# A change to a kernel

A Trainium2 kernel in Tile for eight cores. Each change is traced through the code before it is run; then its result is given, and at the end why.

## The inputs

From the reference program:

~~~python
kernel_name = 'mk_seq_postln_d1_jaxref_r8_1ad984'
~~~

The reference program's inputs, by name, type and shape, before any split over the cores:

~~~text
L0_attn_x: bfloat16 [8, 512, 256]
L0_attn_Wq: bfloat16 [256, 256]
L0_attn_Wk: bfloat16 [64, 256]
L0_attn_Wv: bfloat16 [64, 256]
L0_attn_Wo: bfloat16 [256, 256]
L0_ffn_w_gate: bfloat16 [256, 1024]
L0_ffn_w_up: bfloat16 [256, 1024]
L0_ffn_w_down: bfloat16 [1024, 256]
~~~

## The kernel

This version passes the check below.

~~~python
import numpy as np
import ml_dtypes
import concourse.bass as bass
import concourse.tile as tile
from concourse import mybir
BF = mybir.dt.bfloat16
F32 = mybir.dt.float32
A = mybir.AluOpType
F = mybir.ActivationFunctionType
SCALE = 8.0 ** -0.5
EPS = 1e-5
S, D, H, G = 512, 256, 32, 8
SETS = [(0, 0), (0, 1), (0, 2), (1, 0), (1, 1), (1, 2), (2, 0), (2, 1)]
BLOCKS = [(0, 128), (128, 128), (256, 128), (384, 128)]
def input_shard_spec():
    return {"L0_attn_x": (("core_a", "core_b", "hbm"), None, None)}
def _consts():
    ident = np.eye(128, dtype=np.float32)
    pq = np.zeros((128, 256), np.float32)
    for i in range(3):
        for r in range(4):
            for d in range(8):
                rho, col = 32 * i + 8 * r + d, 32 * r + 8 * i + d
                pq[rho, col] = 1.0
                e, sgn = (d - 4, 1.0) if d >= 4 else (d + 4, -1.0)
                pq[32 * i + 8 * r + e, 128 + col] = sgn
    pkv = np.zeros((128, 192), np.float32)
    for g in range(G):
        for d in range(8):
            c = 8 * g + d
            pkv[c, c] = 1.0
            e, sgn = (d - 4, 1.0) if d >= 4 else (d + 4, -1.0)
            pkv[8 * g + e, 64 + c] = sgn
            pkv[64 + c, 128 + c] = 1.0
    sel = np.zeros((128, 8, 128), np.float32)
    ones = np.zeros((128, 24), np.float32)
    par_of = (np.arange(128) // 32) % 2
    ones[:, 16] = par_of == 0
    ones[:, 17] = par_of == 1
    for s, (t, i) in enumerate(SETS):
        for r in range(4):
            for d in range(8):
                sel[8 * s + d, s, 32 * r + 8 * i + d] = 1.0
                sel[64 + 8 * s + d, s, 32 * r + 8 * i + d] = 1.0
            ones[32 * r + 24 + i, 2 * s + r % 2] = 1.0
            ones[32 * r + 27 + i, 2 * s + r % 2] = 1.0
    inv = 1.0 / 10000.0 ** (np.arange(0, 8, 2, dtype=np.float32) / 8)
    fr = np.einsum("i,j->ij", np.arange(S, dtype=np.float32), inv.astype(np.float32))
    emb = np.concatenate([fr, fr], -1)
    cos = np.tile(np.cos(emb).T, (16, 1))
    sin = np.tile(np.sin(emb).T, (16, 1))
    kcs = np.concatenate([cos[:64], sin[64:]], 0)
    return ident, pq, pkv, ones, cos, sin, kcs, sel
def kernel(tc, ins, outs):
    nc = tc.nc
    out = outs[0]
    x = ins["L0_attn_x"]
    ident, pq, pkv, ones, cos, sin, kcs, sel = _consts()
    bf = ml_dtypes.bfloat16
    cat = lambda *ps: np.ascontiguousarray(np.concatenate(ps, 1))
    c_a = nc.inline_tensor(cat(ident, pkv).astype(bf), name="c_a")
    c_b = nc.inline_tensor(cat(kcs).astype(bf), name="c_b")
    c_c = nc.inline_tensor(cat(pq, cos[:, :128], sin[:, :128], sel[:, 0, :]).astype(bf), name="c_c")
    c_d = nc.inline_tensor(cat(cos[:, 128:], sin[:, 128:]).astype(bf), name="c_d")
    c_e = nc.inline_tensor(np.ascontiguousarray(sel[:, 1:].reshape(128, 896)).astype(bf), name="c_e")
    c_f = nc.inline_tensor(np.ascontiguousarray(ones), name="c_f")
    import contextlib
    with contextlib.ExitStack() as es:
        cp = es.enter_context(tc.tile_pool(name="const", bufs=1))
        wp = es.enter_context(tc.tile_pool(name="work", bufs=2))
        pp = es.enter_context(tc.tile_pool(name="probs", bufs=4))
        psS = es.enter_context(tc.tile_pool(name="psS", bufs=2, space=bass.MemoryType.PSUM))
        psM = es.enter_context(tc.tile_pool(name="psM", bufs=2, space=bass.MemoryType.PSUM))
        psF = es.enter_context(tc.tile_pool(name="psF", bufs=1, space=bass.MemoryType.PSUM))
        es.enter_context(tc.manual_schedule(engines={mybir.EngineType.PE, mybir.EngineType.Activation, mybir.EngineType.DVE, mybir.EngineType.Pool}))
        ca = cp.tile([128, 320], BF, name="ca")
        kcst = cp.tile([128, S], BF, name="kcst")
        cc_ = cp.tile([128, 640], BF, name="cc_")
        trig = cp.tile([128, 2, 384], BF, name="trig")
        selt = cp.tile([128, 7, 128], BF, name="selt")
        onesf = cp.tile([128, 24], F32, name="onesf")
        xs = cp.tile([128, 4, D], BF, name="xs")
        wq = cp.tile([96, 3, D], BF, name="wq")
        wkv = cp.tile([128, D], BF, name="wkv")
        wo = cp.tile([128, 2, D], BF, name="wo")
        wg = cp.tile([128, 2, 1024], BF, name="wg")
        wu = cp.tile([128, 2, 1024], BF, name="wu")
        wd = cp.tile([128, 2, 4, D], BF, name="wd")
        xv = x[0, :, :].rearrange("(t p) d -> p t d", p=128)
        nc.scalar.dma_start(out=ca[:], in_=c_a[:, :])
        nc.sync.dma_start(out=wkv[:64, :], in_=ins["L0_attn_Wk"][:, :])
        nc.sync.dma_start(out=wkv[64:, :], in_=ins["L0_attn_Wv"][:, :])
        nc.scalar.dma_start(out=xs[:, 0:2, :], in_=xv[:, 0:2, :])
        nc.sync.dma_start(out=xs[:, 2:4, :], in_=xv[:, 2:4, :])
        nc.scalar.dma_start(out=kcst[:], in_=c_b[:, :])
        nc.sync.dma_start(out=wq[:, 0:2, :], in_=ins["L0_attn_Wq"][0:192, :].rearrange("(t p) d -> p t d", p=96))
        nc.sync.dma_start(out=cc_[:], in_=c_c[:, :])
        nc.sync.dma_start(out=onesf[:], in_=c_f[:, :])
        nc.sync.dma_start(out=wq[:64, 2, :], in_=ins["L0_attn_Wq"][192:256, :])
        nc.sync.dma_start(out=selt[:], in_=c_e[:, :].rearrange("p (a s) -> p a s", a=7))
        nc.sync.dma_start(out=trig[:], in_=c_d[:, :].rearrange("p (a s) -> p a s", a=2))
        nc.sync.dma_start(out=wo[:], in_=ins["L0_attn_Wo"][:, :].rearrange("(t p) d -> p t d", p=128))
        nc.sync.dma_start(out=wg[:], in_=ins["L0_ffn_w_gate"][:, :].rearrange("(t p) i -> p t i", p=128))
        nc.sync.dma_start(out=wu[:], in_=ins["L0_ffn_w_up"][:, :].rearrange("(t p) i -> p t i", p=128))
        nc.sync.dma_start(out=wd[:], in_=ins["L0_ffn_w_down"][:, :].rearrange("(h j r) n -> j h r n", h=2, r=4))
        idt = ca[:, 0:128]
        pkvt = ca[:, 128:320]
        pqt = cc_[:, 0:256]
        trig0 = cc_[:, 256:512].rearrange("p (a s) -> p a s", a=2)
        sel0 = cc_[:, 512:640]
        zero = cp.tile([128, 512], BF, name="zero")
        nc.vector.memset(zero[:], 0.0)
        mhalf = cp.tile([128, 1], F32, name="mhalf")
        nc.gpsimd.memset(mhalf[:], -0.5)
        xT = cp.tile([128, 2, S], BF, name="xT")
        wqT = cp.tile([128, 3, 2, 256], BF, name="wqT")
        wkvT = cp.tile([128, 2, 192], BF, name="wkvT")
        woT = cp.tile([128, 2, D], BF, name="woT")
        QT = cp.tile([128, 3, S], BF, name="QT")
        KR = cp.tile([128, S], BF, name="KR")
        KF = cp.tile([128, 8, S], BF, name="KF")
        KP = [[cp.tile([128, S], BF, name="KP%d_%d" % (i, j)) for j in range(2)] for i in range(8)]
        V = cp.tile([128, 4, G, 9], BF, name="V")
        nc.gpsimd.memset(V[:, :, :, 8:9], 1.0)
        work = [0.0]
        def mm(o_, l_, r_, start, stop):
            nc.tensor.matmul(o_, l_, r_, start=start, stop=stop)
            n = 1
            for k in r_.shape[1:]:
                n *= k
            work[0] += n * l_.shape[0] / 128.0
        def tr(o_, i_, id_):
            nc.tensor.transpose(o_, i_, id_)
            work[0] += i_.shape[1] * i_.shape[0] / 128.0
        def warm(dst, n):
            nc.tensor.matmul(dst, zero[:, 0:128], zero[:, 0:n], start=True, stop=True)
            work[0] += n
        du = psF.tile([128, 512], F32, name="du", tag="u")
        for _ in range(6):
            warm(du[:], 512)
        pkw = psF.tile([128, 2, 192], F32, name="pkw", tag="g")
        for kt in range(2):
            mm(pkw[:, kt, :], wkv[:, kt * 128:(kt + 1) * 128], pkvt, True, True)
        nc.vector.tensor_copy(wkvT[:], pkw[:])
        pt = [psM.tile([128, 2, 256], BF, name="ptx", tag="om") for _ in range(2)]
        for hf in range(2):
            for tt in range(2):
                for kt in range(2):
                    tr(pt[hf][:, kt, tt * 128:(tt + 1) * 128], xs[:, 2 * hf + tt, kt * 128:(kt + 1) * 128], idt)
        nc.vector.tensor_copy(xT[:, :, 0:256], pt[0][:])
        nc.scalar.copy(xT[:, :, 256:512], pt[1][:])
        scA = psS.tile([128, 1024], F32, name="sc")
        scB = psS.tile([128, 1024], F32, name="sc")
        def wq_t(t, dst):
            n = 96 if t < 2 else 64
            for kt in range(2):
                mm(dst[:, kt * 256:(kt + 1) * 256], wq[:n, t, kt * 128:(kt + 1) * 128], pqt[:n, :], True, True)
        def q_mm(t, c0, cn, da, dr):
            for o_, lo in ((da, 0), (dr, 128)):
                for kt in range(2):
                    mm(o_, wqT[:, t, kt, lo:lo + 128], xT[:, kt, c0:c0 + cn], kt == 0, kt == 1)
        def q_rope(dst, pa, pr, shape, cos_, sin_):
            ta = wp.tile([128, 384], BF, name="ta")
            tb = wp.tile([128, 384], BF, name="tb")
            n = 1
            for k in shape:
                n *= k
            va, vb = ta[:, 0:n], tb[:, 0:n]
            if len(shape) == 2:
                va, vb = (v.rearrange("p (t q) -> p t q", t=shape[0]) for v in (va, vb))
            nc.vector.tensor_tensor(va, pa, cos_, op=A.mult)
            nc.vector.tensor_tensor(vb, pr, sin_, op=A.mult)
            nc.vector.tensor_tensor(dst, va, vb, op=A.add)
        pka = psF.tile([128, 512], F32, name="pka", tag="g")
        for hf in range(2):
            for kt in range(2):
                mm(pka[:, hf * 256:(hf + 1) * 256], wkvT[:, kt, 0:128], xT[:, kt, hf * 256:(hf + 1) * 256], kt == 0, kt == 1)
        for hf in range(2):
            cs = slice(hf * 256, (hf + 1) * 256)
            nc.vector.tensor_tensor(KR[:, cs], pka[:, cs], kcst[:, cs], op=A.mult)
        wq_t(0, scA[:, 0:512])
        nc.scalar.copy(wqT[:, 0].rearrange("p k c -> p (k c)"), scA[:, 0:512])
        wq_t(1, scA[:, 512:1024])
        nc.scalar.copy(wqT[:, 1].rearrange("p k c -> p (k c)"), scA[:, 512:1024])
        pk = psF.tile([128, 512], F32, name="pk", tag="u")
        mm(pk[:], sel0, KR[:], True, True)
        q_mm(0, 0, 128, scB[:, 0:128], scB[:, 128:256])
        wq_t(2, scB[:, 512:1024])
        nc.scalar.activation(KP[0][0][:], pk[:], F.Identity, scale=onesf[:, 16:17], bias=onesf[:, 0:1])
        q_rope(QT[:, 0, 0:128], scB[:, 0:128], scB[:, 128:256], (128,), trig0[:, 0, :], trig0[:, 1, :])
        nc.scalar.copy(wqT[:, 2].rearrange("p k c -> p (k c)"), scB[:, 512:1024])
        nc.vector.tensor_scalar(KP[0][1][:], pk[:], onesf[:, 17:18], onesf[:, 1:2], op0=A.mult, op1=A.add)
        def setup_rest():
            def kp_set(s, tag, engs):
                pk = (psM if tag == "om" else psF).tile([128, 512], F32, name="pk", tag=tag)
                mm(pk[:], selt[:, s - 1, :], KR[:], True, True)
                nc.vector.tensor_copy(KF[:, s, :], pk[:])
                for par in range(2):
                    engs[par].tensor_scalar(KP[s][par][:], KF[:, s, :], onesf[:, 16 + par:17 + par], onesf[:, 2 * s + par:2 * s + par + 1], op0=A.mult, op1=A.add)
            kp_set(1, "u", (nc.vector, nc.vector))
            pv = psM.tile([128, 4, 64], F32, name="pv", tag="om")
            for kt in range(4):
                for k2 in range(2):
                    mm(pv[:, kt, :], xT[:, k2, kt * 128:(kt + 1) * 128], wkvT[:, k2, 128:192], k2 == 0, k2 == 1)
            nc.vector.tensor_copy(V[:, :, :, 0:8], pv[:].rearrange("p k (g d) -> p k g d", g=G))
            yield
            kp_set(2, "om", (nc.vector, nc.gpsimd))
            yield
            kp_set(3, "om", (nc.gpsimd, nc.gpsimd))
            yield
            pa = psF.tile([128, 2, 128], F32, name="pa", tag="g")
            pr = psF.tile([128, 2, 128], F32, name="pr", tag="u")
            for t in (1, 2):
                q_mm(t, 0, 128, pa[:, t - 1, :], pr[:, t - 1, :])
            q_rope(QT[:, 1:3, 0:128], pa[:], pr[:], (2, 128), *(trig0[:, k:k + 1, :].to_broadcast([128, 2, 128]) for k in range(2)))
            yield
            tag = ["g", "u"]
            def rest_q(t):
                pa = psF.tile([128, 384], F32, name="pa", tag="g")
                pr = psF.tile([128, 384], F32, name="pr", tag="u")
                q_mm(t, 128, 384, pa[:], pr[:])
                q_rope(QT[:, t, 128:512], pa[:], pr[:], (384,), trig[:, 0, :], trig[:, 1, :])
            for step in (4, 5, "q0", 6, "q1", 7, "q2"):
                if isinstance(step, int):
                    kp_set(step, "om", (nc.gpsimd, nc.gpsimd))
                else:
                    rest_q(int(step[1]))
                yield
            pt = psM.tile([128, 2, D], BF, name="pto", tag="om")
            for kt in range(2):
                for ot in range(2):
                    tr(pt[:, kt, ot * 128:(ot + 1) * 128], wo[:, ot, kt * 128:(kt + 1) * 128], idt)
            nc.vector.tensor_copy(woT[:], pt[:])
        def scores_exp(b0, bn, heads, pad):
            nh = len(heads)
            sc = psS.tile([128, 1024], F32, name="sc")
            scv = sc[:].rearrange("p (h k q) -> p h k q", h=nh, k=4)
            half = nh // 2
            if pad > 0:
                warm(sc[:, 0:pad], pad)
            for kt in range(4):
                for j in range(half):
                    for jj in (j, j + half):
                        s, r = divmod(heads[jj], 4)
                        p = 64 * (r // 2)
                        mm(scv[:, jj, kt, :], KP[s][r % 2][p:p + 64, kt * 128:(kt + 1) * 128],
                           QT[p:p + 64, SETS[s][0], b0:b0 + bn], True, True)
            pr = pp.tile([128, 1024], BF, name="pr")
            nc.scalar.activation(pr[:], sc[:], F.Exp, scale=SCALE)
            return pr[:].rearrange("p (h k q) -> p h k q", h=nh, k=4)
        def av(o, pr, heads, bn):
            for j, h in enumerate(heads):
                for kt in range(4):
                    mm(o[:bn, h, :], pr[:, j, kt, :], V[:, kt, h // 4, :], kt == 0, kt == 3)
        def layernorm(dst, y, bn):
            st = wp.tile([128, 6], F32, name="st")
            mv = wp.tile([128, 2], F32, name="mv")
            ve = wp.tile([128, 1], F32, name="ve")
            rs = wp.tile([128, 1], F32, name="rs")
            nc.vector.bn_stats(st[:bn, :], y)
            nc.vector.bn_aggr(mv[:bn, :], st[:bn, :])
            nc.vector.tensor_scalar(ve[:bn, :], mv[:bn, 1:2], EPS, None, op0=A.add)
            nc.gpsimd.tensor_tensor(rs[:bn, :], ve[:bn, :], mhalf[:bn, :], op=A.pow)
            nc.vector.tensor_scalar(dst, y, mv[:bn, 0:1], rs[:bn, :], op0=A.subtract, op1=A.mult)
        ffn_done = [0]
        def post(bi, o):
            b0, bn = BLOCKS[bi]
            last = bi == len(BLOCKS) - 1
            def gap(n=1):
                for _ in range(n):
                    yield
            rd = wp.tile([128, H], F32, name="rd")
            on = wp.tile([128, H, 8], BF, name="on")
            nc.vector.reciprocal(rd[:bn, :], o[:bn, :, 8])
            nc.vector.tensor_tensor(on[:bn], o[:bn, :, 0:8], rd[:bn, :].unsqueeze(2).to_broadcast([bn, H, 8]), op=A.mult)
            yield from gap(3)
            onf = on[:].rearrange("p h d -> p (h d)")
            pt = psM.tile([128, 2, 128], BF, name="pt2", tag="om")
            for kt in range(2):
                tr(pt[:, kt, :bn], onf[:bn, kt * 128:(kt + 1) * 128], idt[:bn, :bn])
            oT = wp.tile([128, 2, 128], BF, name="oT")
            nc.vector.tensor_copy(oT[:, :, :bn], pt[:, :, :bn])
            yield from gap()
            pw = psM.tile([128, D], F32, name="pwo", tag="om")
            for kt in range(2):
                mm(pw[:bn, :], oT[:, kt, :bn], woT[:, kt, :], kt == 0, kt == 1)
            y = wp.tile([128, D], F32, name="y")
            tt, p0 = divmod(b0, 128)
            nc.vector.tensor_tensor(y[:bn, :], pw[:bn, :], xs[p0:p0 + bn, tt, :], op=A.add)
            x1 = wp.tile([128, D], BF, name="x1", bufs=3)
            layernorm(x1[:bn, :], y[:bn, :], bn)
            yield from gap(3)
            pt = psM.tile([128, 2, 128], BF, name="pt3", tag="om")
            for kt in range(2):
                tr(pt[:, kt, :bn], x1[:bn, kt * 128:(kt + 1) * 128], idt[:bn, :bn])
            x1T = wp.tile([128, 2, 128], BF, name="x1T")
            nc.vector.tensor_copy(x1T[:, :, :bn], pt[:, :, :bn])
            yield from gap()
            hs = []
            def up_half(pool_tile, w, hf, r0):
                for r in (r0, r0 + 1):
                    for kt in range(2):
                        mm(pool_tile[:, r, :bn], w[:, kt, bass.ds(hf * 512 + r, 128, step=4)], x1T[:, kt, :bn], kt == 0, kt == 1)
            while ffn_done[0] < bi:
                yield
            for hf in range(2):
                pg = psF.tile([128, 4, 128], F32, name="pg", tag="g")
                up_half(pg, wg, hf, 0)
                yield from gap()
                up_half(pg, wg, hf, 2)
                yield from gap()
                th = wp.tile([128, 4, 128], F32, name="th")
                nc.scalar.activation(th[:, :, :bn], pg[:, :, :bn], F.Tanh, scale=0.5)
                pu = psF.tile([128, 4, 128], F32, name="pu", tag="u")
                up_half(pu, wu, hf, 0)
                yield from gap()
                up_half(pu, wu, hf, 2)
                g1 = wp.tile([128, 4, 128], F32, name="g1")
                h = wp.tile([128, 4, 128], F32, name="h")
                nc.vector.scalar_tensor_tensor(g1[:, :, :bn], th[:, :, :bn], 1.0, pg[:, :, :bn], op0=A.add, op1=A.mult)
                nc.vector.tensor_tensor(h[:, :, :bn], g1[:, :, :bn], pu[:, :, :bn], op=A.mult)
                yield from gap()
                a = wp.tile([128, 4, 128], F32, name="a")
                nc.vector.tensor_scalar(a[:, :, :bn].bitcast(mybir.dt.int32), h[:, :, :bn].bitcast(mybir.dt.int32), 0x7FFFFFFF, None, op0=A.bitwise_and)
                mx = wp.tile([128, 2, 128], F32, name="mx")
                mn = wp.tile([128, 2, 128], F32, name="mn")
                av_ = a[:].rearrange("p (u v) q -> p u v q", v=2)
                nc.vector.tensor_tensor(mx[:, :, :bn], av_[:, :, 0, :bn], av_[:, :, 1, :bn], op=A.max)
                nc.vector.tensor_tensor(mn[:, :, :bn], av_[:, :, 0, :bn], av_[:, :, 1, :bn], op=A.min)
                lo = wp.tile([128, 128], F32, name="lo")
                hi = wp.tile([128, 128], F32, name="hi")
                th2 = wp.tile([128, 128], F32, name="th2")
                nc.vector.tensor_tensor(lo[:, :bn], mx[:, 0, :bn], mx[:, 1, :bn], op=A.min)
                nc.vector.tensor_tensor(hi[:, :bn], mn[:, 0, :bn], mn[:, 1, :bn], op=A.max)
                nc.vector.tensor_tensor(th2[:, :bn], lo[:, :bn], hi[:, :bn], op=A.max)
                mk = wp.tile([128, 4, 128], BF, name="mk")
                nc.vector.tensor_tensor(mk[:, :, :bn], a[:, :, :bn], th2[:, :bn].unsqueeze(1).to_broadcast([128, 4, bn]), op=A.is_ge)
                hh = wp.tile([128, 4, 128], BF, name="hh", tag="hh", bufs=3)
                nc.gpsimd.tensor_tensor(hh[:, :, :bn], mk[:, :, :bn], h[:, :, :bn], op=A.mult)
                hs.append(hh)
            yield from gap(4)
            pd = psF.tile([128, D], F32, name="pd", tag="g")
            for hf in range(2):
                for r in range(4):
                    mm(pd[:bn, :], hs[hf][:, r, :bn], wd[:, hf, r, :], hf == 0 and r == 0, hf == 1 and r == 3)
                    if r % 2:
                        yield from gap()
            ffn_done[0] += 1
            y2 = wp.tile([128, D], F32, name="y2")
            nc.vector.scalar_tensor_tensor(y2[:bn, :], pd[:bn, :], 0.5, x1[:bn, :], op0=A.mult, op1=A.add)
            ob = wp.tile([128, D], BF, name="ob", tag="ob%d" % bi, bufs=1)
            every = cp.tile([128, 8, D], BF, name="every%d" % bi)
            layernorm(ob[:bn, :], y2[:bn, :], bn)
            with tc.collective(replica_groups=[list(range(8))], shared_outs=[every[:]], sems=1) as cc:
                (recv,) = cc.sems
                cc.remote_dma_broadcast_einops(every[:], ob[:], remote_sem=recv, repeat="R p f -> S p R f")
                cc.wait_inc(recv, 16, acquire=[every[:]])
            nc.sync.dma_start(out=out[:, b0:b0 + bn, :].rearrange("r p f -> p r f"), in_=every[:bn])
            yield
        chunks = []
        for bi, (b0, bn) in enumerate(BLOCKS):
            if bn == 128:
                hl = [[4 * s + par, 4 * s + par + 2] for s in range(8) for par in range(2)]
            else:
                hl = [[4 * s + r for r in range(4)] for s in range(8)]
            for heads in hl:
                chunks.append((bi, b0, bn, heads, heads is hl[-1]))
        LAG = 2
        os_, prs = {}, {}
        active = [setup_rest()]
        def advance():
            for g in reversed(list(active)):
                if next(g, "end") == "end":
                    active.remove(g)
        def do_av(c):
            bi, b0, bn, heads, last = chunks[c]
            if bi not in os_:
                os_[bi] = psM.tile([128, H, 9], F32, name="o", tag="om")
            av(os_[bi], prs.pop(c), heads, bn)
            if last:
                active.append(post(bi, os_[bi]))
        for c, (bi, b0, bn, heads, last) in enumerate(chunks):
            pad = 0 if c == 0 else int(min(512, max(0, 1200 - work[0])))
            work[0] = 0.0
            prs[c] = scores_exp(b0, bn, heads, pad)
            if c >= LAG:
                do_av(c - LAG)
            advance()
        for c in range(len(chunks) - LAG, len(chunks)):
            do_av(c)
        while active:
            advance()
~~~

## The check

Each version is built for the chip and then run in the instruction-level simulator with its race detector on. The run must end, and the outputs must be finite and agree with the reference within bounds. A version can fail by a data race, a semaphore race, a deadlock, NaN or inf, wrong values, a read of memory that it has not written, or a refusal by the build. The simulator fills memory that was never written with NaN and refuses most reads of bytes that still belong to an earlier tile. Tile gives a tile its slot at its first write; tiles of one tag take their slots in the order in which the code first writes them, while other ready work may be reordered; a deadlock over slots is found when the kernel is built.

## Change 1, to the kernel above

~~~diff
--- before.py
+++ after.py
@@ -112,6 +112,8 @@
         nc.vector.memset(zero[:], 0.0)
         mhalf = cp.tile([128, 1], F32, name="mhalf")
         nc.gpsimd.memset(mhalf[:], -0.5)
+        id2 = cp.tile([128, 128], BF, name="id2")
+        nc.gpsimd.tensor_scalar(id2[:], idt, 2.0, None, op0=A.mult)
         xT = cp.tile([128, 2, S], BF, name="xT")
         wqT = cp.tile([128, 3, 2, 256], BF, name="wqT")
         wkvT = cp.tile([128, 2, 192], BF, name="wkvT")
@@ -252,14 +254,14 @@
             for j, h in enumerate(heads):
                 for kt in range(4):
                     mm(o[:bn, h, :], pr[:, j, kt, :], V[:, kt, h // 4, :], kt == 0, kt == 3)
-        def layernorm(dst, y, bn):
+        def layernorm(dst, y, bn, eps):
             st = wp.tile([128, 6], F32, name="st")
             mv = wp.tile([128, 2], F32, name="mv")
             ve = wp.tile([128, 1], F32, name="ve")
             rs = wp.tile([128, 1], F32, name="rs")
             nc.vector.bn_stats(st[:bn, :], y)
             nc.vector.bn_aggr(mv[:bn, :], st[:bn, :])
-            nc.vector.tensor_scalar(ve[:bn, :], mv[:bn, 1:2], EPS, None, op0=A.add)
+            nc.vector.tensor_scalar(ve[:bn, :], mv[:bn, 1:2], eps, None, op0=A.add)
             nc.gpsimd.tensor_tensor(rs[:bn, :], ve[:bn, :], mhalf[:bn, :], op=A.pow)
             nc.vector.tensor_scalar(dst, y, mv[:bn, 0:1], rs[:bn, :], op0=A.subtract, op1=A.mult)
         ffn_done = [0]
@@ -283,12 +285,11 @@
             yield from gap()
             pw = psM.tile([128, D], F32, name="pwo", tag="om")
             for kt in range(2):
-                mm(pw[:bn, :], oT[:, kt, :bn], woT[:, kt, :], kt == 0, kt == 1)
-            y = wp.tile([128, D], F32, name="y")
-            tt, p0 = divmod(b0, 128)
-            nc.vector.tensor_tensor(y[:bn, :], pw[:bn, :], xs[p0:p0 + bn, tt, :], op=A.add)
+                mm(pw[:bn, kt * 128:(kt + 1) * 128], xT[:, kt, b0:b0 + bn], idt, kt == 0, False)
+            for kt in range(2):
+                mm(pw[:bn, :], oT[:, kt, :bn], woT[:, kt, :], False, kt == 1)
             x1 = wp.tile([128, D], BF, name="x1", bufs=3)
-            layernorm(x1[:bn, :], y[:bn, :], bn)
+            layernorm(x1[:bn, :], pw[:bn, :], bn, EPS)
             yield from gap(3)
             pt = psM.tile([128, 2, 128], BF, name="pt3", tag="om")
             for kt in range(2):
@@ -319,7 +320,6 @@
                 h = wp.tile([128, 4, 128], F32, name="h")
                 nc.vector.scalar_tensor_tensor(g1[:, :, :bn], th[:, :, :bn], 1.0, pg[:, :, :bn], op0=A.add, op1=A.mult)
                 nc.vector.tensor_tensor(h[:, :, :bn], g1[:, :, :bn], pu[:, :, :bn], op=A.mult)
-                yield from gap()
                 a = wp.tile([128, 4, 128], F32, name="a")
                 nc.vector.tensor_scalar(a[:, :, :bn].bitcast(mybir.dt.int32), h[:, :, :bn].bitcast(mybir.dt.int32), 0x7FFFFFFF, None, op0=A.bitwise_and)
                 mx = wp.tile([128, 2, 128], F32, name="mx")
@@ -338,19 +338,18 @@
                 hh = wp.tile([128, 4, 128], BF, name="hh", tag="hh", bufs=3)
                 nc.gpsimd.tensor_tensor(hh[:, :, :bn], mk[:, :, :bn], h[:, :, :bn], op=A.mult)
                 hs.append(hh)
-            yield from gap(4)
+            yield from gap(3)
             pd = psF.tile([128, D], F32, name="pd", tag="g")
+            for kt in range(2):
+                mm(pd[:bn, kt * 128:(kt + 1) * 128], x1T[:, kt, :bn], id2[:], kt == 0, False)
             for hf in range(2):
                 for r in range(4):
-                    mm(pd[:bn, :], hs[hf][:, r, :bn], wd[:, hf, r, :], hf == 0 and r == 0, hf == 1 and r == 3)
-                    if r % 2:
-                        yield from gap()
+                    mm(pd[:bn, :], hs[hf][:, r, :bn], wd[:, hf, r, :], False, hf == 1 and r == 3)
+                yield from gap()
             ffn_done[0] += 1
-            y2 = wp.tile([128, D], F32, name="y2")
-            nc.vector.scalar_tensor_tensor(y2[:bn, :], pd[:bn, :], 0.5, x1[:bn, :], op0=A.mult, op1=A.add)
             ob = wp.tile([128, D], BF, name="ob", tag="ob%d" % bi, bufs=1)
             every = cp.tile([128, 8, D], BF, name="every%d" % bi)
-            layernorm(ob[:bn, :], y2[:bn, :], bn)
+            layernorm(ob[:bn, :], pd[:bn, :], bn, 4 * EPS)
             with tc.collective(replica_groups=[list(range(8))], shared_outs=[every[:]], sems=1) as cc:
                 (recv,) = cc.sems
                 cc.remote_dma_broadcast_einops(every[:], ob[:], remote_sem=recv, repeat="R p f -> S p R f")
~~~

### Trace

1. The diff, hunk by hunk.
 - Hunk 1: new SBUF tile `id2` ([128,128] bf16, pool const), written on Pool as 2·`idt`.
 - Hunk 2: `layernorm` gets an `eps` argument.
 - Hunk 3: the `pw` group (tag "om") starts with two 128-column matmuls of `xT` against `idt`. Tile `y` and its DVE add are removed, and `layernorm` reads `pw` in PSUM.
 - Hunk 4: one `yield` between `h` and `a` is removed.
 - Hunk 5: gap 4 becomes 3. The `pd` group (tag "g") starts with two matmuls of `x1T` against `id2`, the yields move to one per `hf`, `y2` is removed, and `layernorm` reads `pd` with `4 * EPS`.

2. `id2`. The line `nc.gpsimd.tensor_scalar(id2[:], idt, 2.0, None, op0=A.mult)` stands after `idt = ca[:, 0:128]`, so the name is bound. `ca` is written by the first scalar-queue DMA, and Tile records that dependency. Both operands are in SBUF, so Pool's lack of a PSUM port is not touched. Values 0 and 2 are exact in bf16. The next Pool instruction is the memset of `V[:, :, :, 8:9]`; it merely queues later. The first reader of `id2` is the `pd` group of block 0, a tracked dependency. The tile adds 256 bytes per partition, while `y` and `y2` gave back two slots of 1 KiB each.

3. `pw`, contents. For `kt = 0` the matmul gives `xT[:, 0, b0:b0+128].T @ I`, which is tokens b0..b0+127 by features 0..127, into columns 0:128. `kt = 1` gives features 128..255 into columns 128:256. Is token order the same as in `xs[p0:p0+bn, tt, :]`? `xv` puts token t·128+p at `xs[p, t]`; the transpose of `xs[:, 2*hf+tt]` goes to columns (2·hf+tt)·128 of `xT`. For block 3, b0 = 384 comes from hf = 1, tt = 1, hence t = 3. The order agrees, and the transposed bf16 copy loses nothing.

4. `pw`, accumulation bits. Only the first matmul has start. Does columns 128:256 accumulate onto stale data with start False? The Trainium skill's PSUM page states that a start matmul clears the bits of the whole 2 KiB bank in the quadrants that it writes, and that a matmul without it overwrites where the bit is clear. `pw` is [128,256] fp32, 1 KiB, in one padded bank; the first output spans 128 partitions, so all four quadrants are cleared. The second matmul finds clear bits at columns 128:256 and overwrites. The first `woT` matmul then covers columns 0:256 with all bits set and adds, as does the second. TensorE matmuls complete in program order, and these four are traced with no yield between. Another tile's start cannot clear this bank, since live tiles do not share one. The sum is x + attention projection, which was `y`.

5. `layernorm` on `pw`. `bn_stats` and the final `tensor_scalar` run on DVE with one PSUM tensor input; `mv` and `rs` are [P,1] scalars in SBUF. A PSUM fp32 read by VectorE is allowed, and only `rs` goes through Pool, from SBUF `ve` and `mhalf`. 256 elements is no longer a stream than the same call had. The output `x1` is in SBUF.

6. Tag "om" with two slots. `pw` is now held until the write of `x1`. The next om tile of this generator is `pt3`, whose transposes need `x1` anyway. The other slot holds the next block's `o`: block 0's post enters at c = 17, `o` of block 1 is first written at c = 18, and `pt2`, `pw`, `pt3` rotate through the slot that block 0's `o` freed. Could PE wait on a slot whose reader waits on PE? `pw`'s readers need only PE, DVE and Pool work traced before `pt3`, so no cycle forms. `setup_rest` has 11 yields and ends about c = 11, before this.

7. `pd`, contents. `x1T[:, kt].T @ id2` is 2·x1 for features of half `kt`; the bit argument of step 4 holds again: start at `kt = 0` clears the bank, `kt = 1` overwrites columns 128:256, and the eight `wd` matmuls add over 0:256. The last has stop. The group holds 2·x1 + F where formerly y2 = x1 + F/2, so it is exactly 2·y2. Variance is four times as large and `4 * EPS` matches; (2y−2m)/sqrt(4v+4e) equals (y−m)/sqrt(v+e). The values agree.

8. `pd` across the yield. Between hf = 0 and hf = 1, can another "g" tile be demanded? The next post stops at `while ffn_done[0] < bi`, and `ffn_done[0] += 1` comes after the second yield. Scores write psS and `av` writes om. After the increment, the same resumption traces the whole `layernorm` of `pd`, so the next `pg` is traced later and waits only for `pd`'s final DVE read. That read needs Pool's `pow`, which has nothing pending on later PE work. No cycle.

9. `x1T` (two slots) now lives until `pd`. Post 0 starts at c = 17; with 8 yields to the feed-forward part, 6 for the halves and 3 more, its `pd` matmuls are issued near c = 34. The third writer, post 2, starts at c = 49 and writes `x1T` near c = 56. Post 1's `pd` comes near c = 50, and post 3 writes `x1T` near 71. Every slot's last reader is traced before its next writer. `x1` with three slots now dies earlier, at `pt3`.

10. Removed yields. The one between `h` and `a` stood between two DVE instructions, with the Pool multiply into `hh` and, for `hf = 0`, the next half's first `pg` matmuls behind it; `hh` keeps its three slots, and the next block's first `hh` is behind the `ffn_done` gate, after `pd` has been traced. The waits on `hs` are tracked by Tile. The `mm` helper's `r_.shape` for `idt` and `id2[:]` is [128,128], which is valid. The collective lines and the tile `ob` are unaltered.

11. Weighing. The riskiest access is the second opening matmul with start False on columns 128:256; the bank-wide clear by `kt == 0` closes it. The longer lives of `pw`, `pd` and `x1T` close by the tracing order, and the algebra is exact. The forecast is a pass.

Verdict before the run: it passes the check (chance of passing: 88 in 100).

### Result

The version passed the check.

## Why change 1 passed

A near version deadlocked:

~~~text
concourse.bass_interp.DeadlockException: Deadlock detected!
Tile pt2_732 (needed by I-733, InstMatmult from kernel.py::135) is waiting for a slot of tag 'om' of pool 'psM' (bufs=2); all of that tag's slots are held by o_680, pwo_729.
If the tiles on a line above must be live at the same time, raise bufs= for their tag or give some of them another tag.
Core 0, ins I-734, InstMatmult from kernel.py::135 deadlocked waiting for instruction I-733, InstMatmult from kernel.py::135 to start in instruction I-734
Core 0, ins I-736, InstTensorCopy from kernel.py::287 deadlocked waiting for instruction I-733, InstMatmult from kernel.py::135 to complete in instruction I-736
[cut]
~~~

From that version to this one:

~~~diff
--- before.py
+++ after.py
@@ -277,7 +277,4 @@
             nc.vector.tensor_tensor(on[:bn], o[:bn, :, 0:8], rd[:bn, :].unsqueeze(2).to_broadcast([bn, H, 8]), op=A.mult)
             yield from gap(3)
-            pw = psM.tile([128, D], F32, name="pwo", tag="om")
-            for kt in range(2):
-                mm(pw[:bn, kt * 128:(kt + 1) * 128], xT[:, kt, b0:b0 + bn], idt, kt == 0, False)
             onf = on[:].rearrange("p h d -> p (h d)")
             pt = psM.tile([128, 2, 128], BF, name="pt2", tag="om")
@@ -287,4 +284,7 @@
             nc.vector.tensor_copy(oT[:, :, :bn], pt[:, :, :bn])
             yield from gap()
+            pw = psM.tile([128, D], F32, name="pwo", tag="om")
+            for kt in range(2):
+                mm(pw[:bn, kt * 128:(kt + 1) * 128], xT[:, kt, b0:b0 + bn], idt, kt == 0, False)
             for kt in range(2):
                 mm(pw[:bn, :], oT[:, kt, :bn], woT[:, kt, :], False, kt == 1)
~~~

The easiest break is the tag "om", which has two slots. When post of block 0 resumes after `gap(3)` (c = 20), block 1's `o` has held one slot since c = 18, so `pt2`, `pwo` and `pt3` share the other one in turn.

In this version `pt2` is written first and freed by `nc.vector.tensor_copy(oT[:, :, :bn], pt[:, :, :bn])`. Only then does the line `mm(pw[:bn, kt * 128:(kt + 1) * 128], xT[:, kt, b0:b0 + bn], idt, kt == 0, False)` take the slot. Everything that `pw` still needs (`oT`, `woT`) is then traced before it, and its last read is in `layernorm`.

The near version wrote those seed matmuls ahead of `pt2`. Its message says that `pt2_732` waits while the slots are held by `o_680` and `pwo_729`. `pwo_729` cannot be freed before its `oT` matmuls and `layernorm`, which need `oT`, which is copied from `pt2_732`. That is a cycle. `o_680` is likely block 1's `o`; the message does not name the block.

The rule comes from the code and the message: a slot stays held until its tile's last access, and the tiles of one tag take their slots in first-write order. The seeded sum itself rests on the Trainium skill's PSUM page: a start matmul clears the whole bank's bits in its quadrants, so columns 128:256 are overwritten.

On a chip. No chip run of this version is shown, and a pass in the simulator leaves that open.

The trace in hindsight. The forecast was right. Step 6 decided it: it placed block 1's `o` in one slot, let `pt2`, `pw` and `pt3` take the other in turn, and saw that the readers of `pw` need only work traced earlier. Steps 4 and 7 closed the values. Recounted: `setup_rest` has 11 yields; post 0 issues `pd` at 17 + 8 + 6 + 3 = 34; post 1 at 50; `x1T` is written at 56 for block 2 and 71 for block 3. The pass settles the build's slot order for "om" and "g", and the simulator's agreement on the two seeded groups.

To carry over. When a PSUM accumulation group gets an early seed matmul, list the tiles of its tag that are first written between the seed and the group's last reader: if finishing the group needs one of them, a free slot must remain for it.
